# A change to a kernel

A Trainium2 kernel in raw Bass. Each change is traced through the code before it is run; then its result is given, and at the end why.

## The inputs

The reference program's inputs, by name, type and shape:

~~~text
L0_attn_x: float32 [4, 512, 128]
L0_attn_wq: float32 [128, 128]
L0_attn_wk: float32 [128, 128]
L0_attn_wv: float32 [128, 128]
L0_attn_wo: float32 [128, 128]
L0_ffn_wqkv: float32 [2, 128, 1536]
L0_ffn_q_scale: float32 [2, 64]
L0_ffn_k_scale: float32 [2, 64]
L0_ffn_wo: float32 [2, 512, 128]
L0_ffn_ln_g: float32 [2, 128]
L0_ffn_ln_b: float32 [2, 128]
L0_ffn_w1: float32 [2, 128, 682]
L0_ffn_b1: float32 [2, 682]
L0_ffn_w2: float32 [2, 341, 128]
L0_ffn_b2: float32 [2, 128]
L1_attn_w_qkv: float32 [128, 6144]
L1_attn_w_out: float32 [1024, 128]
L1_ffn_router_w: float32 [128, 8]
L1_ffn_router_b: float32 [8]
L1_ffn_W1: float32 [8, 128, 512]
L1_ffn_b1: float32 [8, 512]
L1_ffn_W2: float32 [8, 512, 128]
L1_ffn_b2: float32 [8, 128]
L2_attn_time_mix_k: float32 [1, 1, 128]
L2_attn_time_mix_v: float32 [1, 1, 128]
L2_attn_time_mix_r: float32 [1, 1, 128]
L2_attn_time_decay: float32 [128]
L2_attn_time_first: float32 [128]
L2_attn_Wk: float32 [128, 128]
L2_attn_Wv: float32 [128, 128]
L2_attn_Wr: float32 [128, 128]
L2_attn_Wo: float32 [128, 128]
L2_ffn_Wr: float32 [8, 128]
L2_ffn_Wqkv: float32 [8, 128, 384]
L2_ffn_Wo: float32 [8, 128, 128]
L3_attn_norm_w: float32 [128]
L3_attn_norm_b: float32 [128]
L3_attn_W_in: float32 [256, 128]
L3_attn_b_in: float32 [256]
L3_attn_A: float32 [256, 16]
L3_attn_B_ssm: float32 [256, 16]
L3_attn_C_ssm: float32 [256, 16]
L3_attn_W_out: float32 [128, 256]
L3_attn_b_out: float32 [128]
L3_ffn_gate_w: float32 [64, 128]
L3_ffn_w_gate: float32 [64, 96, 128]
L3_ffn_w_up: float32 [64, 96, 128]
L3_ffn_w_down: float32 [64, 128, 96]
~~~

## The kernel

This version passes the check below. Parts that the changes do not touch are left out, as marked.

~~~python
from contextlib import ExitStack
import concourse.bass as bass
from concourse import mybir
from concourse.alu_op_type import AluOpType as ALU
ACT = mybir.ActivationFunctionType
AX = mybir.AxisListType.X
F32 = mybir.dt.float32
BF16 = mybir.dt.bfloat16
U32 = mybir.dt.uint32
P = 128
B, S, D = 4, 512, 128
TB = S // P
NT = B * TB
EPS = 1e-5
NEG = -1e30
class Chain:
    def __init__(self, eng, sem, base=0):
        self.eng, self.sem, self.base, self.n = eng, sem, base, 0
    def __call__(self, ins):
        self.n += 1
        return ins.then_inc(self.sem, 1)
    def wait(self, back=0):
        self.eng.wait_ge(self.sem, self.base + self.n - back)
class LayerNorm:
    STEPS = 2 * TB + 5
    def __init__(self, nc, ctx, name, core):
        sb = nc.sbuf_tensor
# ... lines 28 to 37 left out
    def vector(self, dve, n, src, dst):
        self.statistics(dve, n, src)
        self.finish(dve, n, src, dst)
    def statistics(self, dve, n, src):
        step = Chain(dve, self.step, n * self.STEPS)
        for t in range(TB):
            step(dve.bn_stats(self.stats[:, t, :], src(t)))
        step.wait()
        dve.memset(self.corr[:, 0:1], 0.0)
        for t in range(TB):
            step(dve.bn_aggr(self.mv[:, t, :], self.stats[:, t, :]))
        step.wait()
        step(dve.tensor_scalar(self.spread[:, :], self.mv[:, :, 1], EPS, None, ALU.add))
    def finish(self, dve, n, src, dst):
        step = Chain(dve, self.step, n * self.STEPS + 2 * TB + 1)
        dve.wait_ge(self.rooted, n + 1)
        step(dve.tensor_tensor(self.corr[:, :], self.guess[:, :], self.guess[:, :], ALU.mult))
        step.wait()
        step(dve.tensor_tensor(self.corr[:, :], self.corr[:, :], self.spread[:, :], ALU.mult))
        step.wait()
        step(dve.tensor_scalar(self.corr[:, :], self.corr[:, :], -0.5, 1.5, ALU.mult, ALU.add))
        step.wait()
        step(dve.tensor_tensor(self.rstd[:, :], self.corr[:, :], self.guess[:, :], ALU.mult))
        step.wait()
        assert step.n == self.STEPS - 2 * TB - 1
        for t in range(TB):
            dve.tensor_scalar(dst(t), src(t), self.mv[:, t, 0:1], self.rstd[:, t:t + 1],
                              ALU.subtract, ALU.mult).then_inc(self.ready, 1)
    def root(self, pool, n):
        pool.wait_ge(self.step, n * self.STEPS + 2 * TB + 1)
        pool.tensor_tensor(self.guess[:, :], self.spread[:, :], self.minus_half, ALU.pow).then_inc(self.rooted, 1)
class Core:
    def __init__(self, nc, ctx, dram):
        self.nc, self.dram, self.w = nc, dram, {}
        def sb(name, shape, dt=F32):
            return ctx.enter_context(nc.sbuf_tensor(name, shape, dt))
        self.sb = sb
        self.X = sb("X", [P, NT + TB, D])
        self.cf = sb("const_f32", [P, CONST_COLS])
        self.ident = self.cf[:, C_IDENT:C_IDENT + P]
        self.minus_half = self.cf[:, C_HALF:C_HALF + TB]
        self.ones_row = self.cf[0:1, C_ONES:C_ONES + P]
        self.identb = sb("ident_bf16", [P, P], BF16)
        self.causal = sb("causal_bf16", [P, P], BF16)
        self.band = sb("band_bf16", [P, 64 + P], BF16)
        self.pair_mask = sb("pair_mask_bf16", [P, P], BF16)
        self.arena = sb("arena", [P, ARENA])
        self.x_loaded = ctx.enter_context(nc.semaphore("x_loaded"))
        self.const_loaded = ctx.enter_context(nc.semaphore("const_loaded"))
        self.stored = ctx.enter_context(nc.semaphore("stored"))
        self.n_loads = {}
        self.of_layer = []
        self.loaded = {}
        self.ctx = ctx
    def semaphore(self, ctx, name):
        sem = ctx.enter_context(self.nc.semaphore(name))
        self.of_layer.append(sem)
        return sem
    def retire(self):
        sems, self.of_layer = self.of_layer, []
        with self.nc.Block() as block:
            @block.gpsimd
            def _(pool):
                for sem in sems:
                    pool.sem_clear(sem)
    def load(self, eng, stage, dst, src):
        if stage not in self.loaded:
            self.loaded[stage] = self.ctx.enter_context(self.nc.semaphore(f"{stage}_weights"))
            self.n_loads[stage] = 0
        self.n_loads[stage] += 16
        eng.dma_start(dst, src).then_inc(self.loaded[stage], 16)
    def wait_weights(self, eng, stage):
        eng.wait_ge(self.loaded[stage], self.n_loads[stage])
def turn(pe, core, ln, n, xn, ps, turned):
    for t in range(TB):
        pe.wait_ge(ln.ready, n * TB + t + 1)
        last = pe.transpose(ps[:, t * P:(t + 1) * P], xn[:, t, :], core.ident)
    last.then_inc(turned, 1)
def add_to_stream(dve, core, b, ps, done):
# ... lines 117 to 122 stand in the diff
        def sem(name):
            return core.semaphore(ctx, "L2a_" + name)
# ... lines 125 to 155 stand in the diff
            def _(sp):
# ... lines 157 to 275 stand in the diff
        def sb(name, shape, dt=F32):
            return ctx.enter_context(nc.sbuf_tensor("L3a_" + name, shape, dt))
        def sem(name):
            return core.semaphore(ctx, "L3a_" + name)
        ln = LayerNorm(nc, ctx, "L3a_ln", core)
        w = core.w["L3a"]
        xo = sb("xo", [P, TB, D])
        xn = sb("xn", [P, TB, D])
        xT = sb("xT", [P, S])
        hT = sb("hT", [P, CH, S])
        decay = sb("decay", [NS, S])
        drive = sb("drive", [NS, S])
        states = sb("states", [NS, S])
        yT = sb("yT", [P, CH, S])
        psT, psA, psU, psY = (ctx.enter_context(nc.psum_tensor("L3a_ps" + c, [P, S], F32)) for c in "TAUY")
        psH = ctx.enter_context(nc.psum_tensor("L3a_psH", [P, CH, S], F32))
        turned, xt_ready, h_done, h_ready, au_done, rates_ready = (
            sem(n) for n in ("turned", "xt_ready", "h_done", "h_ready", "au_done", "rates_ready"))
        vec, states_ready, yt_done, yt_ready, out_done, added = (
            sem(n) for n in ("vec", "states_ready", "yt_done", "yt_ready", "out_done", "added"))
        VEC = 2
        nw, nb = w["cols"][:, 0:1], w["cols"][:, 1:2]
        with nc.Block() as block:
            @block.gpsimd
            def _(pool):
                ln.root(pool, 0)
                ln.root(pool, 1)
                with pool.Fori(0, B) as b:
                    ln.root(pool, b * 2 + 2)
                    ln.root(pool, b * 2 + 3)
            @block.scalar
            def _(act):
                core.wait_weights(act, "L3a")
                with act.Fori(0, B) as b:
                    act.wait_ge(turned, b + 1)
                    act.activation(xT[:, :], psT[:, :], ACT.Identity, bias=nb, scale=nw).then_inc(xt_ready, 1)
                    for c in range(CH):
                        act.wait_ge(h_done, b * CH + c + 1)
                        act.activation(hT[:, c, :], psH[:, c, :], ACT.Identity,
                                       bias=w["cols"][:, 2 + c:3 + c]).then_inc(h_ready, 1)
                    act.wait_ge(au_done, b + 1)
                    act.activation(decay[:, :], psA[0:NS, :], ACT.Tanh, scale=0.5).then_inc(rates_ready, 1)
                    act.activation(drive[:, :], psU[0:NS, :], ACT.Copy).then_inc(rates_ready, 1)
                    for c in range(CH):
                        act.wait_ge(yt_done, b * CH + c + 1)
                        act.activation(yT[:, c, :], psH[:, c, :], ACT.Copy).then_inc(yt_ready, 1)
            @block.tensor
            def _(pe):
                core.wait_weights(pe, "L3a")
                with pe.Fori(0, B) as b:
                    for t in range(TB):
                        pe.wait_ge(ln.ready, b * 2 * TB + TB + t + 1)
                        last = pe.transpose(psT[:, t * P:(t + 1) * P], xn[:, t, :], core.ident)
                    last.then_inc(turned, 1)
                    pe.wait_ge(xt_ready, b + 1)
                    for c in range(CH):
                        pe.matmul(psH[:, c, :], w["in"][:, c * P:(c + 1) * P], xT[:, :],
# ... lines 333 to 343 left out
                    for t in range(TB):
                        o = psY[:, t * P:(t + 1) * P]
# ... lines 346 to 350 left out
            def _(dve):
                def normalise_twice(b, tokens):
                    ln.vector(dve, b * 2, tokens, lambda t: xo[:, t, :])
                    dve.wait_ge(ln.ready, b * 2 * TB + TB)
                    ln.vector(dve, b * 2 + 1, lambda t: xo[:, t, :], lambda t: xn[:, t, :])
                normalise_twice(0, lambda t: core.X[:, t, :])
                with dve.Fori(0, B) as b:
                    c = Chain(dve, vec, b * VEC)
                    x = core.X[:, bass.ds(b * TB, TB), :]
                    c(dve.tensor_tensor(x, x, xo[:, :, :], ALU.add))
                    c.wait()
                    dve.wait_ge(turned, b + 1)
                    normalise_twice(b + 1, lambda t: core.X[:, b * TB + TB + t, :])
# ... lines 364 to 369 left out
                    add_to_stream(dve, core, b, psY[:, :], added)
                    dve.wait_ge(added, b + 1)
                    assert c.n == VEC
def layer1_ffn(nc, core):
    E, FC = 8, 4
    STATS_AT, NORM_AT, TURN_AT, ROUTE_AT, CHOOSE_AT, GATES_AT = 1, 2, 3, 4, 5, 6
    with ExitStack() as ctx:
        def sb(name, shape, dt=F32):
            return ctx.enter_context(nc.sbuf_tensor("L1f_" + name, shape, dt))
        def sem(name):
            return core.semaphore(ctx, "L1f_" + name)
        ln = LayerNorm(nc, ctx, "L1f_ln", core)
        w = core.w["L1f"]
        xn = sb("xn", [P, TB, D])
        xT = sb("xT", [P, S])
# ... lines 385 to 388 left out
        first = sb("first", [P, TB, E])
# ... lines 390 to 398 left out
        psT, psL = (ctx.enter_context(nc.psum_tensor("L1f_ps" + c, [P, S], F32)) for c in "TL")
        psH = ctx.enter_context(nc.psum_tensor("L1f_psH", [P, FC, S], F32))
        psY = ctx.enter_context(nc.psum_tensor("L1f_psY", [P, 2, S], F32))
        names = ("turned xt_ready xt_moved logits_done vec margin_ready exp_ready gates_ready gates_moved gates_turned "
                 "gatesT_ready bias_done bias_added h_done h_ready y_done y_used").split()
        (turned, xt_ready, xt_moved, logits_done, vec, margin_ready, exp_ready, gates_ready, gates_moved, gates_turned,
         gatesT_ready, bias_done, bias_added, h_done, h_ready, y_done, y_used) = (sem(n) for n in names)
        VEC = 17
        order = core.cf[:, C_ORDER8:C_ORDER8 + E].unsqueeze(1).to_broadcast([P, TB, E])
        with nc.Block() as block:
            @block.gpsimd
            def _(pool):
                ln.root(pool, 0)
                with pool.Fori(0, B) as b:
                    ln.root(pool, b + 1)
            @block.scalar
            def _(act):
                core.wait_weights(act, "L1f")
                def copy_tokens(b):
                    act.wait_ge(turned, b + 1)
                    act.activation(xT_next[:, :], psT[:, :], ACT.Copy).then_inc(xt_ready, 1)
# ... lines 420 to 425 left out
                def exp_of_margin(b):
                    act.wait_ge(margin_ready, b + 1)
                    act.activation(e21[:, :], e21[:, :], ACT.Exp).then_inc(exp_ready, 1)
                copy_tokens(0)
# ... lines 430 to 432 left out
                with act.Fori(0, B) as b:
                    for e in range(E):
                        for f in range(FC):
                            rectify(b, e + 1, f)
                        if e == TURN_AT:
                            copy_tokens(b + 1)
# ... lines 439 to 441 left out
            def _(pe):
                core.wait_weights(pe, "L1f")
                def route(b):
                    pe.wait_ge(xt_ready, b + 1)
# ... lines 446 to 450 left out
                def expand(b, e, tokens, first=False):
                    for f in range(FC):
                        if not first:
                            pe.wait_ge(h_ready, (b * E + e - 1) * FC + f + 1)
                        pe.matmul(psH[:, f, :], w["W1"][:, e % E, f * P:(f + 1) * P], tokens[:, :],
                                  start=True, stop=True).then_inc(h_done, 1)
                def contract(b, e):
# ... lines 458 to 460 left out
                    for t in range(TB):
                        for f in range(FC):
                            last = pe.matmul(psY[:, e % 2, t * P:(t + 1) * P], hT[:, e % 2, f, t * P:(t + 1) * P],
                                             w["W2"][:, e, f, :], start=f == 0, stop=f == FC - 1)
                    last.then_inc(y_done, 1)
                turn(pe, core, ln, 0, xn, psT, turned)
                route(0)
                expand(0, 0, xT_next, first=True)
                with pe.Fori(0, B) as b:
                    for e in range(E):
                        if e == 0:
                            pe.wait_ge(xt_moved, b + 1)
                        expand(b, e + 1, xT if e + 1 < E else xT_next)
                        if e == 0:
                            pe.wait_ge(gates_moved, b + 1)
                            for t in range(TB):
                                last = pe.transpose(psT[0:E, t * P:(t + 1) * P], gates[:, t, :], core.ident)
# ... lines 478 to 485 left out
                        if e == TURN_AT:
                            turn(pe, core, ln, b + 1, xn, psT, turned)
# ... lines 488 to 491 left out
            def _(dve):
                def choose(b):
                    c = Chain(dve, vec, b * VEC)
                    dve.wait_ge(logits_done, b + 1)
                    c(dve.tensor_copy(logits[:, :, :], psL[:, 0:TB * E].rearrange("p (t e) -> p t e", t=TB)))
                    for k, chosen in enumerate((first, second)):
# ... lines 498 to 513 left out
                    dve.tensor_tensor(e21[:, :], best[:, 1, :], best[:, 0, :], ALU.subtract).then_inc(margin_ready, 1)
                    return c.n
                def weigh(b, n):
                    c = Chain(dve, vec, b * VEC + n)
# ... lines 518 to 520 left out
                    c(dve.reciprocal(g1[:, :], g2[:, :]))
                    c.wait()
                    c(dve.tensor_tensor(g2[:, :], g1[:, :], e21[:, :], ALU.mult))
                    c(dve.tensor_tensor(first[:, :, :], first[:, :, :],
# ... lines 525 to 538 left out
                dve.wait_ge(xt_ready, 1)
                dve.tensor_copy(xT[:, :], xT_next[:, :]).then_inc(xt_moved, 1)
                move_gates(0)
                with dve.Fori(0, B) as b:
                    def next_tokens(t):
                        return core.X[:, b * TB + TB + t, :]
                    dve.wait_ge(gates_turned, b + 1)
                    dve.tensor_copy(gatesT[:, :], psT[0:E, :]).then_inc(gatesT_ready, 1)
                    dve.wait_ge(gates_moved, b + 1)
                    for e in range(E):
# ... lines 549 to 568 left out
                        if e == GATES_AT:
                            weigh(b + 1, chain)
                            dve.wait_ge(h_done, (b * E + E) * FC)
                            dve.tensor_copy(xT[:, :], xT_next[:, :]).then_inc(xt_moved, 1)
# ... lines 573 to 580 left out
def layer0_attn(nc, core):
# ... lines 582 to 597 left out
    with ExitStack() as ctx:
        def sb(name, shape, dt=F32):
            return ctx.enter_context(nc.sbuf_tensor("L0a_" + name, shape, dt))
        def sem(name):
            return core.semaphore(ctx, "L0a_" + name)
        ln = LayerNorm(nc, ctx, "L0a_ln", core)
        w = core.w["L0a"]
        xn = sb("xn", [P, TB, D])
        xT = sb("xT", [P, S])
        rot = sb("rot", [P, 2, S])
        part = sb("part", [P, 2, S])
# ... lines 609 to 626 left out
        psR = ctx.enter_context(nc.psum_tensor("L0a_psR", [P, 2, S], F32))
        psA = ctx.enter_context(nc.psum_tensor("L0a_psA", [P, 2, S], F32))
        psB = ctx.enter_context(nc.psum_tensor("L0a_psB", [P, 2, S], F32))
        (setup, values_laid, filled, emptied, rot_ready, leading, left, parts_ready, q_picked, k_picked, q_ready,
         k_ready, scores_done, max_ready, max_split, max_turned, max_rows, keyed_done, probs_ready, inv_ready) = (
            sem(n) for n in (
                "setup values_laid filled emptied rot_ready leading left parts_ready q_picked k_picked q_ready "
                "k_ready scores_done max_ready max_split max_turned max_rows keyed_done probs_ready inv_ready").split())
        SETUP = 4
# ... lines 636 to 642 left out
        with nc.Block() as block:
# ... lines 644 to 647 left out
            def _(act):
                def copy_tokens(count):
                    act.wait_ge(filled, count + 1)
                    act.activation(xT[:, :], psO[:, :], ACT.Copy).then_inc(emptied, 1)
                def copy_values(count, half):
                    act.wait_ge(filled, count + 1)
                    act.activation(v[half][:, :, :, 0:DH], psO[:, :].rearrange("p (t h d) -> p t h d", t=TB, h=H),
                                   ACT.Copy).then_inc(emptied, 1)
                def copy_sums(count):
                    act.wait_ge(filled, count + 1)
                    act.activation(o_heads[:, :], psO[:, :], ACT.Copy).then_inc(emptied, 1)
                def leading_part(b, half, j, i):
# ... lines 660 to 663 left out
                    act.activation(parts[:, half, j, i, :], (part if i else rot)[:, j, :],
                                   ACT.Copy).then_inc(leading, 1)
                def stack_queries(b, n):
                    act.wait_ge(q_picked, b * H + n + 1)
                    act.activation(q_stack[0:ROWS, n % KEEP, :], psR[0:ROWS, 0, :], ACT.Copy).then_inc(q_ready, 1)
                def step(b, half, n):
# ... lines 670 to 682 left out
                    act.activation(q_stack[ROWS:ROWS + PARTS, n % KEEP, :], psM[ROWS:ROWS + PARTS, :],
                                   ACT.Copy).then_inc(max_rows, 1)
                    stack_queries(b, n + STACK)
                    if n == 0:
                        act.wait_ge(emptied, fills(b, "tokens"))
                    if n >= PSLOTS and (n - PSLOTS) % PER == 0:
                        act.wait_ge(filled, fills(b, f"sums {(n - PSLOTS) // PER}") + 1)
                    for u in range(NU):
                        act.wait_ge(keyed_done, (b * H + n) * NU + u + 1)
                        act.activation(probs[:, n % PSLOTS, unit_at[u]:unit_at[u] + unit_width_t(u)],
                                       psB[:, (n * NU + u) % 2, 0:unit_width_t(u)], ACT.Exp).then_inc(probs_ready, 1)
# ... lines 694 to 703 left out
                with act.Fori(0, B // 2) as pair:
                    for half in range(2):
# ... lines 706 to 709 left out
                        act.wait_ge(filled, fills(b, "out turned") + 1)
                        act.activation(oT[:, :], psO[:, :], ACT.Copy).then_inc(emptied, 1)
            @block.tensor
            def _(pe):
# ... lines 714 to 808 left out
                pe.wait_ge(setup, SETUP)
# ... lines 810 to 866 left out
            def _(dve):
# ... lines 868 to 930 left out
                with dve.Fori(0, B // 2) as pair:
                    for half in range(2):
                        b = pair * 2 + half
                        def next_tokens(t):
                            return core.X[:, (pair * 2 + half + 1) * TB + t, :]
# ... lines 936 to 963 left out
def layer1_attn(nc, core):
    H = 8
    SCALE = float(D) ** -0.5
    KINDS = 4
    AU, VU, AC, VO = range(KINDS)
# ... lines 969 to 972 left out
    with ExitStack() as ctx:
        def sb(name, shape, dt=F32):
            return ctx.enter_context(nc.sbuf_tensor("L1a_" + name, shape, dt))
        def sem(name):
            return core.semaphore(ctx, "L1a_" + name)
        ln = LayerNorm(nc, ctx, "L1a_ln", core)
        w = core.w["L1a"]
        xn = sb("xn", [P, TB, D])
        xT = sb("xT", [P, S])
# ... lines 982 to 989 left out
        sums = sb("sums", [P, TB])
# ... lines 991 to 994 left out
        psJ = ctx.enter_context(nc.psum_tensor("L1a_psJ", [P, 2, S], F32))
        psD = ctx.enter_context(nc.psum_tensor("L1a_psD", [P, S], F32))
        psS = ctx.enter_context(nc.psum_tensor("L1a_psS", [P, NU, S], F32))
        psP = ctx.enter_context(nc.psum_tensor("L1a_psP", [P, S], F32))
# ... lines 999 to 1010 left out
        VEC = 8
        FOLDS = 3 * H // TB
        after = core.cf[:, C_AFTER:C_AFTER + P].unsqueeze(1).to_broadcast([P, TB, P])
        with nc.Block() as block:
# ... lines 1015 to 1020 left out
            def _(act):
                def evacuate(b, h, kind):
                    act.wait_ge(proj_done, (b * H + h) * KINDS + kind + 1)
                    act.activation(proj[:, h % RING, kind, :], psJ[:, kind % 2, :], ACT.Copy,
                                   scale=SCALE if kind == AC else 1.0).then_inc(proj_ready, 1)
# ... lines 1026 to 1043 left out
                def copy_tokens(b):
                    act.wait_ge(turned, b + 1)
                    act.activation(xT_next[:, :], psP[:, :], ACT.Copy).then_inc(xt_ready, 1)
# ... lines 1047 to 1074 left out
            def _(pe):
                core.wait_weights(pe, "L1a")
                def project(b, h, kind, first=False):
                    if not (first and kind < 2):
                        pe.wait_ge(proj_ready, (b * H + h) * KINDS + kind - 1)
                    weights = (w["qkv"][:, h % H, W_VU, :] if kind == VU else
                               folded[:, (AU, AC, VO).index(kind), h % H, :])
                    ps = psJ[:, kind % 2, :]
                    if kind in (VU, VO):
                        for t in range(TB):
                            last = pe.matmul(ps[:, t * P:(t + 1) * P], tokens_of(h)[:, t * P:(t + 1) * P], weights,
                                             start=True, stop=True)
                    else:
                        last = pe.matmul(ps, weights, tokens_of(h)[:, :], start=True, stop=True)
                    last.then_inc(proj_done, 1)
# ... lines 1090 to 1173 left out
            def _(dve):
# ... lines 1175 to 1191 left out
                with dve.Fori(0, B) as b:
                    def next_tokens(t):
                        return core.X[:, b * TB + TB + t, :]
# ... lines 1195 to 1229 left out
def layer0_ffn(nc, core):
# ... lines 1231 to 1233 left out
    CH = (HID + P - 1) // P
    last_rows = HID - (CH - 1) * P
    K = WIN + P
    QK_SCALE = 8.0
# ... lines 1238 to 1240 left out
    KINDS = [(1, t) for t in range(TB)] + [(0, t) for t in range(TB)]
    NQK = len(KINDS)
    NPOOL = NQK - 2
    with ExitStack() as ctx:
        def sb(name, shape, dt=F32):
            return ctx.enter_context(nc.sbuf_tensor("L0f_" + name, shape, dt))
        def sem(name):
            return core.semaphore(ctx, "L0f_" + name)
        ln = LayerNorm(nc, ctx, "L0f_ln", core)
# ... lines 1250 to 1257 left out
        root = sb("root", [P, 2, TB, H])
# ... lines 1259 to 1262 left out
        part = sb("part", [P, 2, S])
# ... lines 1264 to 1268 left out
        sums = sb("sums", [P, TB, H])
# ... lines 1270 to 1276 left out
        gated = qk[:, 1, 0:CH, :]
        psS = ctx.enter_context(nc.psum_tensor("L0f_psS", [P, 4, S], F32))
        psP = ctx.enter_context(nc.psum_tensor("L0f_psP", [P, 2, S], F32))
        psO = ctx.enter_context(nc.psum_tensor("L0f_psO", [P, S], F32))
        psX = ctx.enter_context(nc.psum_tensor("L0f_psX", [P, S], F32))
# ... lines 1282 to 1291 left out
        VEC = 2 * 20
# ... lines 1293 to 1302 left out
        with nc.Block() as block:
# ... lines 1304 to 1333 left out
            def _(act):
# ... lines 1335 to 1342 left out
                with act.Fori(0, B) as b:
                    for l in range(DEPTH):
# ... lines 1345 to 1358 left out
                        for m in range(NQK):
# ... lines 1360 to 1363 left out
                            ps = psX[:, :] if m % 2 else psP[:, t % 2, :]
                            act.activation(qkT[:, 1 - m % 2, :, t * P:(t + 1) * P],
                                           ps.rearrange("p (g k) -> p g k", g=HU), ACT.Copy).then_inc(qkt_ready, 1)
                        for n in range(NU + 3):
                            if n < NU:
# ... lines 1369 to 1374 left out
                                for g in range(HU):
                                    hd, k0 = half * HU + g, first_key(t)
                                    last = act.activation(probs[:, n % 2, g, k0:K],
                                                          scores_of(n)[:, g % 2, g // 2, k0:K], ACT.Exp, bias=bias[:, t, hd:hd + 1],
                                                          scale=inv_norm[:, 0, t, hd:hd + 1],
# ... lines 1380 to 1393 left out
                        act.activation(hT[:, :], psX[:, :], ACT.Identity, bias=w["ln"][:, 2 * l + 1:2 * l + 2],
                                       scale=w["ln"][:, 2 * l:2 * l + 1]).then_inc(ht_ready, 1)
                        for c in range(CH):
                            act.wait_ge(g_done, bl * CH + c + 1)
                            col = w["b1"][0:rows(c), (l * 2 + 1) * CH + c:(l * 2 + 1) * CH + c + 1]
                            ps = psS[:, 3, :] if c == 0 else psP[:, c - 1, :]
# ... lines 1400 to 1402 left out
            def _(pe):
# ... lines 1404 to 1466 left out
                with pe.Fori(0, B) as b:
                    for l in range(DEPTH):
# ... lines 1469 to 1493 left out
                        for m in range(NQK):
# ... lines 1495 to 1506 left out
                            for g in range(HU):
                                ps = psX[:, g * P:(g + 1) * P] if m % 2 else psP[:, t % 2, g * P:(g + 1) * P]
# ... lines 1509 to 1529 left out
                        for c in range(CH):
                            ps = psS[:, 3, :] if c == 0 else psP[:, c - 1, :]
# ... lines 1532 to 1544 left out
            def _(dve):
# ... lines 1546 to 1555 left out
                def inverse(c, bl, j):
                    scale = 1.0 if j else QK_SCALE
# ... lines 1558 to 1569 left out
                with dve.Fori(0, B) as b:
                    ln.vector(dve, b * 3, lambda t: core.X[:, b * TB + t, :], lambda t: x[:, t, :])
                    c = Chain(dve, vec, b * VEC)
                    for l in range(DEPTH):
# ... lines 1574 to 1577 left out
                        for n in range(NQK):
                            j, t = KINDS[n]
                            ps = psS[:, n % 4, :]
# ... lines 1581 to 1662 left out
def layer2_ffn(nc, core):
    E, TOPK = 8, 64
    PAIRS = E // 2
    ROT = 32
    SCALE = float(D) ** -0.5
# ... lines 1668 to 1670 left out
    with ExitStack() as ctx:
        def sb(name, shape, dt=F32):
            return ctx.enter_context(nc.sbuf_tensor("L2f_" + name, shape, dt))
        def sem(name):
            return core.semaphore(ctx, "L2f_" + name)
        ln = LayerNorm(nc, ctx, "L2f_ln", core)
        w = core.w["L2f"]
        xg = sb("xg", [P, NT + TB, G])
        xT = sb("xT", [P, S])
# ... lines 1680 to 1686 left out
        (turned, xt_ready, logits_done, exp_ready, top, angles, rank_turned, rank_ready) = (
            sem(n) for n in "turned xt_ready logits_done exp_ready top angles rank_turned rank_ready".split())
        with ExitStack() as first:
            psT = first.enter_context(nc.psum_tensor("L2f_psT", [P, S], F32))
            psL = first.enter_context(nc.psum_tensor("L2f_psL", [P, S], F32))
            psK = first.enter_context(nc.psum_tensor("L2f_psK", [P, 2, S], F32))
            with nc.Block() as block:
# ... lines 1694 to 1706 left out
                def _(act):
                    core.wait_weights(act, "L2f")
                    for b in range(B):
# ... lines 1710 to 1714 left out
                        act.activation(score[b * BP:b * BP + E, :], psL[b * BP:b * BP + E, :], ACT.Exp,
                                       scale=-1.0).then_inc(exp_ready, 1)
# ... lines 1717 to 1762 left out
        weighted = sb("weighted", [P, TB, E * TOPK])
# ... lines 1764 to 1768 left out
        part = sb("part", [P, 2, PAIRS, 2 * ROT])
        qkT = sb("qkT", [P, 2, S])
        neg_max = sb("neg_max", [P, PAIRS])
        sums = sb("sums", [P, PAIRS])
# ... lines 1773 to 1777 left out
        psA = ctx.enter_context(nc.psum_tensor("L2f_psA", [P, 2, S], F32))
        psQ = ctx.enter_context(nc.psum_tensor("L2f_psQ", [P, PAIRS, S], F32))
        psT = ctx.enter_context(nc.psum_tensor("L2f_psT2", [P, S], F32))
        psS = ctx.enter_context(nc.psum_tensor("L2f_psS", [P, S], F32))
# ... lines 1782 to 1788 left out
        VEC = 8
# ... lines 1790 to 1968 left out
def layer3_ffn(nc, core):
    E, INTER, TOPK, CAP = 64, 96, 8, 32
    T = B * S
    PER = P // CAP
    TILES = E // PER
    ROW = D + E
    TB_BANKS = NT // 4
    with ExitStack() as ctx:
        def sb(name, shape, dt=F32):
            return ctx.enter_context(nc.sbuf_tensor("L3f_" + name, shape, dt))
        def sem(name):
            return core.semaphore(ctx, "L3f_" + name)
        ln = LayerNorm(nc, ctx, "L3f_ln", core)
# ... lines 1982 to 1985 left out
        xT = sb("xT", [P, S])
# ... lines 1987 to 1994 left out
        first = sb("first", [E, CAP])
# ... lines 1996 to 2006 left out
        gate = sb("gate", [P, TILES])
# ... lines 2008 to 2014 left out
        VEC = 12
# ... lines 2016 to 2018 left out
        with ExitStack() as routing:
            psT = routing.enter_context(nc.psum_tensor("L3f_psT", [P, S], F32))
            psL = routing.enter_context(nc.psum_tensor("L3f_psL", [P, S], F32))
            psK = routing.enter_context(nc.psum_tensor("L3f_psK", [P, S], F32))
            psF = routing.enter_context(nc.psum_tensor("L3f_psF", [P, S], F32))
            psN = routing.enter_context(nc.psum_tensor("L3f_psN", [P, S], F32))
            with nc.Block() as block:
# ... lines 2026 to 2086 left out
                def _(dve):
                    core.wait_weights(dve, "L3g")
                    def normalise(b):
                        ln.vector(dve, b, lambda t: core.X[:, b * TB + t, :], lambda t: xg[:, b * TB + t, 0:D])
# ... lines 2091 to 2143 left out
        psG, psH, psU, psY = (ctx.enter_context(nc.psum_tensor("L3f_ps" + c, [P, S], F32)) for c in "GHUY")
# ... lines 2145 to 2299 left out
        core.w[stage] = {}
# ... lines 2301 to 2327 left out
        core = Core(nc, ctx, dram)
        constants_ready = ctx.enter_context(nc.semaphore("constants_ready"))
        place_weights(nc, ctx, core, [stage for stage in WEIGHTS if stage not in EARLY])
# ... lines 2331 to 2372 left out
def lay_out(a):
# ... lines 2374 to 2402 left out
    scale = dh ** -0.5
# ... lines 2404 to 2475 left out
~~~

## The check

Each version is built for the chip and then run in the instruction-level simulator with its race detector on. The run must end, and the outputs must be finite and agree with the reference within bounds. A version can fail by a data race, a semaphore race, a deadlock, NaN or inf, wrong values, a read of memory that it has not written, or a refusal by the build. The simulator fills memory that was never written with NaN and refuses most reads of bytes that still belong to an earlier tile.

## Change 1, to the kernel above

~~~diff
--- before.py
+++ after.py
@@ -117,6 +117,7 @@
     x = core.X[:, bass.ds(b * TB, TB), :]
     dve.tensor_tensor(x, x, ps.rearrange("p (t d) -> p t d", t=TB), ALU.add).then_inc(done, 1)
 def layer2_attn(nc, core):
+    KINDS = 3
     with ExitStack() as ctx:
         def sb(name, shape, dt=F32):
             return ctx.enter_context(nc.sbuf_tensor("L2a_" + name, shape, dt))
@@ -125,31 +126,34 @@
         ln = LayerNorm(nc, ctx, "L2a_ln", core)
         w = core.w["L2a"]
         xn = sb("xn", [P, TB, D])
-        xT = sb("xT", [P, S + 1])
-        mixed = sb("mixed", [P, 3, S])
+        xT = sb("xT", [P, 2, S + 1])
         one_less_mix = sb("one_less_mix", [P, 3])
+        current = sb("current", [P, KINDS, D])
+        previous = sb("previous", [P, KINDS, D])
         neg_decay = sb("neg_decay", [P, 1])
         decay_row = sb("decay_row", [P, S])
-        top = sb("top", [P, S + 1])
-        num = sb("num", [P, S + 1])
-        den = sb("den", [P, S + 1])
-        ww = sb("ww", [P, S])
-        peak = sb("peak", [P, S])
-        diff = sb("diff", [P, 4, S])
-        gate = sb("gate", [P, S])
-        tmp = sb("tmp", [P, S])
-        out_num = sb("out_num", [P, S])
-        out_den = sb("out_den", [P, S])
-        res = sb("res", [P, S])
+        top = sb("top", [P, 2, S + 1])
+        num = sb("num", [P, 2, S + 1])
+        den = sb("den", [P, 2, S + 1])
+        peak = sb("peak", [P, 2, S])
+        diff = sb("diff", [P, 2, 4, S])
+        gate = sb("gate", [P, 2, S])
+        part = sb("part", [P, S])
+        out_num = sb("out_num", [P, 2, S])
+        out_den = sb("out_den", [P, 2, S])
+        res = sb("res", [P, 2, S])
         psT = ctx.enter_context(nc.psum_tensor("L2a_psT", [P, S], F32))
         psY = ctx.enter_context(nc.psum_tensor("L2a_psY", [P, S], F32))
-        psK, psV, psR = (ctx.enter_context(nc.psum_tensor("L2a_ps" + c, [P, S], F32)) for c in "KVR")
-        setup, exp_decay, mixing, banks_used = sem("setup"), sem("exp_decay"), sem("mixing"), sem("banks_used")
-        turned, xt_ready, mixed_ready, projected = sem("turned"), sem("xt_ready"), sem("mixed_ready"), sem("projected")
-        vec, diffs_ready, exps_ready, res_ready, y_ready, added = (
-            sem("vec"), sem("diffs_ready"), sem("exps_ready"), sem("res_ready"), sem("y_ready"), sem("added"))
-        VEC = 13
-        SETUP = 7
+        psR = ctx.enter_context(nc.psum_tensor("L2a_psR", [P, S], F32))
+        psK = ctx.enter_context(nc.psum_tensor("L2a_psK", [P, 2, S], F32))
+        psV = ctx.enter_context(nc.psum_tensor("L2a_psV", [P, 2, S], F32))
+        (setup, exp_decay, turned, xt_ready, k_done, v_done, r_done, vec, top_ready, peak_ready, diffs_ready,
+         last_diff, gate_ready, exps_ready, last_exp, num_ready, den_ready, v_used, pooled, out_num_ready,
+         out_den_ready, gated, inverted, decayed, res_ready, y_ready, added) = (sem(n) for n in (
+             "setup exp_decay turned xt_ready k_done v_done r_done vec top_ready peak_ready diffs_ready "
+             "last_diff gate_ready exps_ready last_exp num_ready den_ready v_used pooled out_num_ready "
+             "out_den_ready gated inverted decayed res_ready y_ready added").split())
+        SETUP = 16
         mix_of, first = w["mix"], w["cols"][:, 1:2]
         with nc.Block() as block:
             @block.sync
@@ -157,119 +161,188 @@
                 load_late_weights(core, sp)
             @block.gpsimd
             def _(pool):
+                def last_difference(b):
+                    pool.wait_ge(peak_ready, b + 1)
+                    if b >= 2:
+                        pool.wait_ge(pooled, (b - 1) * 2)
+                    pool.tensor_tensor(diff[:, b % 2, 2, :], top[:, b % 2, 0:S], peak[:, b % 2, :],
+                                       ALU.subtract).then_inc(last_diff, 1)
+                def output(b):
+                    i = b % 2
+                    pool.wait_ge(last_exp, b + 1)
+                    pool.wait_ge(num_ready, b + 1)
+                    pool.tensor_tensor(part[:, :], diff[:, i, 2, :], num[:, i, 0:S], ALU.mult).then_inc(pooled, 1)
+                    pool.wait_ge(den_ready, b + 1)
+                    if b >= 2:
+                        pool.wait_ge(res_ready, b - 1)
+                    pool.tensor_tensor(out_den[:, i, :], diff[:, i, 2, :], den[:, i, 0:S], ALU.mult).then_inc(pooled, 1)
+                    pool.wait_ge(pooled, b * 2 + 2)
+                    pool.tensor_tensor(out_den[:, i, :], out_den[:, i, :], diff[:, i, 3, :],
+                                       ALU.add).then_inc(out_den_ready, 1)
+                    pool.wait_ge(v_used, b + 1)
+                    pool.tensor_tensor(out_num[:, i, :], out_num[:, i, :], part[:, :],
+                                       ALU.add).then_inc(out_num_ready, 1)
+                    pool.wait_ge(out_num_ready, b + 1)
                 ln.root(pool, 0)
-                with pool.Fori(0, B) as b:
-                    ln.root(pool, b + 1)
+                ln.root(pool, 1)
+                for b in range(B):
+                    last_difference(b)
+                    output(b)
+                    if b + 2 < B:
+                        ln.root(pool, b + 2)
             @block.scalar
             def _(act):
                 core.wait_weights(act, "L2a")
                 act.activation(neg_decay[:, :], w["cols"][:, 0:1], ACT.Exp).then_inc(exp_decay, 1)
                 def copy_tokens(b):
                     act.wait_ge(turned, b + 1)
-                    act.activation(xT[:, 1:S + 1], psT[:, :], ACT.Copy).then_inc(xt_ready, 1)
+                    if b >= 2:
+                        act.wait_ge(r_done, b - 1)
+                    act.activation(xT[:, b % 2, 1:S + 1], psT[:, :], ACT.Copy).then_inc(xt_ready, 1)
+                def exponentials(b):
+                    i = b % 2
+                    for n, j in enumerate((0, 1, 3)):
+                        act.wait_ge(diffs_ready, b * 3 + n + 1)
+                        act.activation(diff[:, i, j, :], diff[:, i, j, :], ACT.Exp).then_inc(exps_ready, 1)
+                    act.wait_ge(last_diff, b + 1)
+                    act.activation(diff[:, i, 2, :], diff[:, i, 2, :], ACT.Exp).then_inc(last_exp, 1)
+                    act.wait_ge(r_done, b + 1)
+                    if b >= 2:
+                        act.wait_ge(gated, b - 1)
+                    act.activation(gate[:, i, :], psR[:, :], ACT.Exp, scale=-1.0).then_inc(gate_ready, 1)
                 copy_tokens(0)
-                with act.Fori(0, B) as b:
-                    act.wait_ge(projected, b + 1)
-                    act.activation(gate[:, :], psR[:, :], ACT.Exp, scale=-1.0).then_inc(exps_ready, 1)
-                    for j in range(4):
-                        act.wait_ge(diffs_ready, b * 4 + j + 1)
-                        act.activation(diff[:, j, :], diff[:, j, :], ACT.Exp).then_inc(exps_ready, 1)
-                    copy_tokens(b + 1)
+                for b in range(B):
+                    exponentials(b)
+                    if b + 1 < B:
+                        copy_tokens(b + 1)
             @block.tensor
             def _(pe):
-                core.wait_weights(pe, "L2a")
+                pe.wait_ge(setup, SETUP)
                 def project(b):
-                    pe.wait_ge(mixed_ready, b + 1)
-                    for j, ps in enumerate((psK, psV, psR)):
-                        last = pe.matmul(ps[:, :], w["kvr"][:, j, :], mixed[:, j, :], start=True, stop=True)
-                    last.then_inc(projected, 1)
-                turn(pe, core, ln, 0, xn, psT, turned)
-                project(0)
-                with pe.Fori(0, B) as b:
-                    turn(pe, core, ln, b + 1, xn, psT, turned)
-                    pe.wait_ge(banks_used, b + 1)
-                    pe.wait_ge(exps_ready, b * 5 + 1)
-                    project(b + 1)
+                    pe.wait_ge(xt_ready, b + 1)
+                    i = b % 2
+                    for j, (ps, done) in enumerate(((psK[:, i, :], k_done), (psV[:, i, :], v_done), (psR[:, :], r_done))):
+                        if j == 0 and b >= 2:
+                            pe.wait_ge(diffs_ready, (b - 1) * 3)
+                        if j == 1 and b >= 2:
+                            pe.wait_ge(v_used, b - 1)
+                        if j == 2 and b >= 1:
+                            pe.wait_ge(gate_ready, b)
+                        pe.matmul(ps, current[:, j, :], xT[:, i, 1:S + 1], start=True, stop=False)
+                        pe.matmul(ps, previous[:, j, :], xT[:, i, 0:S], start=False, stop=True).then_inc(done, 1)
+                def write(b):
                     pe.wait_ge(res_ready, b + 1)
+                    if b >= 1:
+                        pe.wait_ge(added, b)
                     for t in range(TB):
-                        last = pe.matmul(psY[:, t * P:(t + 1) * P], res[:, t * P:(t + 1) * P], w["out"][:, :],
+                        last = pe.matmul(psY[:, t * P:(t + 1) * P], res[:, b % 2, t * P:(t + 1) * P], w["out"][:, :],
                                          start=True, stop=True)
                     last.then_inc(y_ready, 1)
+                for b in range(B):
+                    if b >= 1:
+                        pe.wait_ge(xt_ready, b)
+                    turn(pe, core, ln, b, xn, psT, turned)
+                    project(b)
+                    if b >= 2:
+                        write(b - 2)
+                write(B - 2)
+                write(B - 1)
             @block.vector
             def _(dve):
                 core.wait_weights(dve, "L2a")
+                def tokens(b):
+                    return lambda t: core.X[:, b * TB + t, :]
+                def normal(t):
+                    return xn[:, t, :]
+                def normalise(b):
+                    if b >= 1:
+                        dve.wait_ge(turned, b)
+                    ln.finish(dve, b, tokens(b), normal)
+                def differences(b):
+                    i = b % 2
+                    k, now, before = psK[:, i, :], top[:, i, 1:S + 1], top[:, i, 0:S]
+                    dve.wait_ge(k_done, b + 1)
+                    if b >= 2:
+                        dve.wait_ge(last_diff, b - 1)
+                    dve.tensor_tensor_scan(now, decay_row[:, :], k, -1e30, ALU.add, ALU.max).then_inc(top_ready, 1)
+                    dve.wait_ge(top_ready, b + 1)
+                    if b >= 2:
+                        dve.wait_ge(out_den_ready, b - 1)
+                    dve.tensor_tensor(diff[:, i, 0, :], k, now, ALU.subtract).then_inc(diffs_ready, 1)
+                    dve.scalar_tensor_tensor(out=diff[:, i, 1, :], in0=before, scalar=neg_decay[:, 0:1], in1=now,
+                                             op0=ALU.subtract, op1=ALU.subtract).then_inc(diffs_ready, 1)
+                    dve.scalar_tensor_tensor(out=peak[:, i, :], in0=k, scalar=first, in1=before,
+                                             op0=ALU.add, op1=ALU.max).then_inc(peak_ready, 1)
+                    dve.wait_ge(peak_ready, b + 1)
+                    dve.scalar_tensor_tensor(out=diff[:, i, 3, :], in0=k, scalar=first, in1=peak[:, i, :],
+                                             op0=ALU.add, op1=ALU.subtract).then_inc(diffs_ready, 1)
+                def sums(b):
+                    i = b % 2
+                    c = Chain(dve, vec, b)
+                    dve.wait_ge(v_done, b + 1)
+                    dve.wait_ge(exps_ready, b * 3 + 1)
+                    if b >= 2:
+                        dve.wait_ge(out_num_ready, b - 1)
+                    c(dve.tensor_tensor(res[:, i, :], diff[:, i, 0, :], psV[:, i, :], ALU.mult))
+                    dve.wait_ge(exps_ready, b * 3 + 2)
+                    dve.tensor_tensor_scan(den[:, i, 1:S + 1], diff[:, i, 1, :], diff[:, i, 0, :], 0.0,
+                                           ALU.mult, ALU.add).then_inc(den_ready, 1)
+                    c.wait()
+                    dve.tensor_tensor_scan(num[:, i, 1:S + 1], diff[:, i, 1, :], res[:, i, :], 0.0,
+                                           ALU.mult, ALU.add).then_inc(num_ready, 1)
+                    dve.wait_ge(exps_ready, b * 3 + 3)
+                    dve.tensor_tensor(out_num[:, i, :], diff[:, i, 3, :], psV[:, i, :], ALU.mult).then_inc(v_used, 1)
+                def quotient(b):
+                    i = b % 2
+                    dve.wait_ge(out_den_ready, b + 1)
+                    dve.wait_ge(gate_ready, b + 1)
+                    dve.scalar_tensor_tensor(out=out_den[:, i, :], in0=gate[:, i, :], scalar=1.0, in1=out_den[:, i, :],
+                                             op0=ALU.add, op1=ALU.mult).then_inc(gated, 1)
+                    dve.wait_ge(gated, b + 1)
+                    dve.reciprocal(gate[:, i, :], out_den[:, i, :]).then_inc(inverted, 1)
+                    dve.wait_ge(inverted, b + 1)
+                    dve.wait_ge(out_num_ready, b + 1)
+                    dve.tensor_tensor(res[:, i, :], out_num[:, i, :], gate[:, i, :], ALU.mult).then_inc(res_ready, 1)
+                def add(b):
+                    dve.wait_ge(y_ready, b + 1)
+                    add_to_stream(dve, core, b, psY[:, :], added)
                 c = Chain(dve, setup)
-                c(dve.memset(xT[:, 0:1], 0.0))
-                c(dve.memset(top[:, 0:1], -1e30))
-                c(dve.memset(num[:, 0:1], 0.0))
-                c(dve.memset(den[:, 0:1], 0.0))
+                ln.statistics(dve, 0, tokens(0))
+                for i in range(2):
+                    c(dve.memset(xT[:, i, 0:1], 0.0))
+                    c(dve.memset(top[:, i, 0:1], -1e30))
+                    c(dve.memset(num[:, i, 0:1], 0.0))
+                    c(dve.memset(den[:, i, 0:1], 0.0))
                 c(dve.memset(decay_row[:, :], 0.0))
                 c(dve.tensor_scalar(one_less_mix[:, :], mix_of, -1.0, 1.0, ALU.mult, ALU.add))
+                ln.finish(dve, 0, tokens(0), normal)
+                for j in range(KINDS):
+                    dve.tensor_scalar(current[:, j, :], w["kvr"][:, j, :], mix_of[:, j:j + 1], None,
+                                      ALU.mult).then_inc(setup, 1)
+                dve.wait_ge(setup, 13)
+                for j in range(KINDS):
+                    dve.tensor_scalar(previous[:, j, :], w["kvr"][:, j, :], one_less_mix[:, j:j + 1], None,
+                                      ALU.mult).then_inc(setup, 1)
                 dve.wait_ge(exp_decay, 1)
-                c.wait()
-                c(dve.tensor_scalar(decay_row[:, :], decay_row[:, :], neg_decay[:, 0:1], None, ALU.subtract))
-                c.wait()
-                assert c.n == SETUP
-                def mix(b):
-                    c = Chain(dve, mixing, b * 5)
-                    dve.wait_ge(xt_ready, b + 1)
-                    for j in range(3):
-                        c(dve.tensor_scalar(mixed[:, j, :], xT[:, 0:S], one_less_mix[:, j:j + 1], None, ALU.mult))
-                    for j in range(3):
-                        c.wait(2)
-                        last = dve.scalar_tensor_tensor(out=mixed[:, j, :], in0=xT[:, 1:S + 1],
-                                                        scalar=mix_of[:, j:j + 1], in1=mixed[:, j, :],
-                                                        op0=ALU.mult, op1=ALU.add)
-                        c(last) if j < 2 else last.then_inc(mixed_ready, 1)
-                    assert c.n == 5
-                ln.vector(dve, 0, lambda t: core.X[:, t, :], lambda t: xn[:, t, :])
-                mix(0)
-                with dve.Fori(0, B) as b:
-                    def next_tokens(t):
-                        return core.X[:, b * TB + TB + t, :]
-                    c = Chain(dve, vec, b * VEC)
-                    dve.wait_ge(projected, b + 1)
-                    c(dve.tensor_tensor_scan(top[:, 1:S + 1], decay_row[:, :], psK[:, :], -1e30, ALU.add, ALU.max))
-                    c.wait()
-                    dve.tensor_tensor(diff[:, 0, :], psK[:, :], top[:, 1:S + 1], ALU.subtract).then_inc(diffs_ready, 1)
-                    c(dve.tensor_tensor(tmp[:, :], top[:, 0:S], decay_row[:, :], ALU.add))
-                    c.wait()
-                    dve.tensor_tensor(diff[:, 1, :], tmp[:, :], top[:, 1:S + 1], ALU.subtract).then_inc(diffs_ready, 1)
-                    c(dve.tensor_scalar(ww[:, :], psK[:, :], first, None, ALU.add))
-                    c.wait()
-                    c(dve.tensor_tensor(peak[:, :], ww[:, :], top[:, 0:S], ALU.max))
-                    c.wait()
-                    dve.tensor_tensor(diff[:, 2, :], top[:, 0:S], peak[:, :], ALU.subtract).then_inc(diffs_ready, 1)
-                    dve.tensor_tensor(diff[:, 3, :], ww[:, :], peak[:, :], ALU.subtract).then_inc(diffs_ready, 1)
-                    ln.statistics(dve, b + 1, next_tokens)
-                    dve.wait_ge(exps_ready, b * 5 + 2)
-                    c(dve.tensor_tensor(tmp[:, :], diff[:, 0, :], psV[:, :], ALU.mult))
-                    dve.wait_ge(exps_ready, b * 5 + 3)
-                    c.wait()
-                    c(dve.tensor_tensor_scan(num[:, 1:S + 1], diff[:, 1, :], tmp[:, :], 0.0, ALU.mult, ALU.add))
-                    c(dve.tensor_tensor_scan(den[:, 1:S + 1], diff[:, 1, :], diff[:, 0, :], 0.0, ALU.mult, ALU.add))
-                    dve.wait_ge(exps_ready, b * 5 + 5)
-                    ln.finish(dve, b + 1, next_tokens, lambda t: xn[:, t, :])
-                    dve.tensor_tensor(out_num[:, :], diff[:, 3, :], psV[:, :], ALU.mult).then_inc(banks_used, 1)
-                    c.wait()
-                    c(dve.tensor_tensor(tmp[:, :], diff[:, 2, :], num[:, 0:S], ALU.mult))
-                    c(dve.tensor_tensor(out_den[:, :], diff[:, 2, :], den[:, 0:S], ALU.mult))
-                    c.wait()
-                    dve.wait_ge(banks_used, b + 1)
-                    c(dve.tensor_tensor(out_num[:, :], out_num[:, :], tmp[:, :], ALU.add))
-                    c(dve.tensor_tensor(out_den[:, :], out_den[:, :], diff[:, 3, :], ALU.add))
-                    c.wait()
-                    c(dve.scalar_tensor_tensor(out=out_den[:, :], in0=gate[:, :], scalar=1.0, in1=out_den[:, :],
-                                               op0=ALU.add, op1=ALU.mult))
-                    c.wait()
-                    mix(b + 1)
-                    c(dve.reciprocal(out_den[:, :], out_den[:, :]))
-                    c.wait()
-                    dve.tensor_tensor(res[:, :], out_num[:, :], out_den[:, :], ALU.mult).then_inc(res_ready, 1)
-                    dve.wait_ge(y_ready, b + 1)
-                    add_to_stream(dve, core, b, psY[:, :], added)
-                    dve.wait_ge(added, b + 1)
-                    assert c.n == VEC, c.n
+                dve.tensor_scalar(decay_row[:, :], decay_row[:, :], neg_decay[:, 0:1], None,
+                                  ALU.subtract).then_inc(decayed, 1)
+                ln.statistics(dve, 1, tokens(1))
+                dve.wait_ge(decayed, 1)
+                for b in range(B):
+                    differences(b)
+                    if b + 1 < B:
+                        normalise(b + 1)
+                    if b >= 1:
+                        quotient(b - 1)
+                    sums(b)
+                    if b + 2 < B:
+                        ln.statistics(dve, b + 2, tokens(b + 2))
+                    if b >= 2:
+                        add(b - 2)
+                quotient(B - 1)
+                add(B - 2)
+                add(B - 1)
+                dve.wait_ge(added, B)
 def layer3_attn(nc, core):
     NS, CH = 16, 2
     with ExitStack() as ctx:
~~~

### Trace

1. Hunks in order.
- `KINDS = 3` is added.
- `xT`, `top`, `num`, `den`, `peak`, `diff`, `gate`, `out_num`, `out_den`, `res` gain a 2-slot axis. `mixed`, `ww`, `tmp` go; `current`, `previous`, `part` come.
- PSUM: `psK` and `psV` take 2 banks each; `psT`, `psY`, `psR` take one each.
- Semaphores: a new set of 27, `SETUP = 16`.
- Pool: computes `diff[:, i, 2]`, the products and the sums `out_den`, `out_num`.
- ACT: loops unrolled, exponentials per slot, gate exponential last.
- PE: waits `setup`, uses two accumulating matmuls per kind, and delays `write` by two batches.
- DVE: new setup, `differences`, `sums`, `quotient`, delayed `add`.

2. PSUM space and groups. Banks are 1+1+1+2+2 = 7 of 8. Each `start=True, stop=False` matmul is followed directly by its `start=False, stop=True` partner on the same full bank, so no second group opens inside it. The maths holds: `current` scales the rows of `kvr` by mix and `previous` by one minus mix, with xT columns 1:S+1 and 0:S.

3. Setup count. The chain gives 4*2 memsets, the `decay_row` memset and `one_less_mix`: 10. Three `current` make 13, three `previous` make 16. `dve.wait_ge(setup, 13)` orders `one_less_mix` and the `decay_row` memset before their readers. PE's wait at 16 covers both weight tables and xT column 0. PE no longer waits for the weights itself, but DVE did before incrementing `setup`, so `w["out"]` is covered too. `neg_decay` is covered by `exp_decay`, the new `decay_row` by `decayed`.

4. LayerNorm counts. STEPS = 13. statistics(0) reaches 9, finish(0) 13, statistics(1) 22. `root(1)` waits for 22, which lies after finish(0)'s reads of `guess`. root(2) waits for 35, reached by statistics(2) in DVE trip 0; root(3) waits for 48, reached in trip 1. The counts agree.

5. Does the new order deadlock? Trip 0: differences(0) needs k_done 1; finish(1) needs turned 1 and rooted 2, both available; sums(0) needs exps_ready 1..3. ACT then finishes the gate and copies tokens 1, letting PE project(1) run. Pool output(0) needs sums(0) and then does root(2). Trip 1: finish(2) needs rooted 3, available. Trip 2: PE project(2) needs diffs_ready 3, v_used 1, gate_ready 2; write(0) needs res_ready 1 from quotient(0), trip 1. add(0) needs y_ready 1. Last trip: write(1) needs added 1, from add(0). The tail write(2), write(3) need added 2 and 3, given by add(1) and add(2). No cycle appears.

6. Tokens and turned data. `xn` is rewritten only after turned b. `psT` is rewritten after xt_ready b. `xT[:, b%2]` is rewritten after r_done b-1, and matmuls complete in program order, so the K and V matmuls of batch b-2 are done as well. All three close.

7. `top`, `peak`, `diff` slots at b=2. DVE waits last_diff 1 before the scan, so Pool has read `top` and `peak` of batch 0. It waits out_den_ready 1 before rewriting `diff`, so Pool has read `diff[:, 0, 3]`. Pool's own rewrite of `diff[:, 0, 2]` waits pooled 2. The order (0, 1, 3) of ACT matches the three increments of `diffs_ready`. These hold.

8. Is `gate[:, i]` safe? ACT waits only `gated` b-1, and quotient(b-2) later writes `gate` by `reciprocal` and reads it in the final product. At b=2, gated 1 alone would leave those open. However, the same ACT function already waited diffs_ready 9, from DVE instructions that stand after quotient(0) on the strictly FIFO queue. The reciprocal was moreover waited on through `inverted`. That answers the doubt.

9. `psK` for batch 2 waits diffs_ready 3, whose last increment follows the peak read. `psV` waits v_used 1, after both reads. `psR` waits gate_ready b. `psY` waits added b. Readers therefore leave each bank before PE returns. Each instruction takes at most one PSUM tensor, such as k or `psV` beside SBUF.

10. `num`, `den`, `out_num` at b=2: sums(2) waits out_num_ready 1, Pool's last step for batch 0, before any of its writes. `out_den` on Pool waits res_ready 1. `part` is reused only after Pool waits out_num_ready.

11. `res` now has two uses: temporary in `sums(b)`, `c(dve.tensor_tensor(res[:, i, :], diff[:, i, 0, :], psV[:, i, :], ALU.mult))`, and the output operand that PE reads in `write`: `res[:, b % 2, t * P:(t + 1) * P]`. Does anything hold sums(b) until write(b-2) has read the slot?
- b=0 and 1: no earlier reader.
- b=2, slot 0: quotient(0) filled `res[:, 0]` in DVE trip 1. PE runs turn(2), project(2), then write(0), which reads `res[:, 0]`.
- sums(2) writes `res[:, 0]` after v_done 3, exps_ready 7 and out_num_ready 1. v_done 3 is incremented inside project(2), ahead of write(0).

12. Could another wait cover it indirectly? write(0)'s only signal is y_ready 1, incremented by its last matmul. DVE waits y_ready 1 in add(0), placed after sums(2) in trip 2. In trip 2 before sums(2), DVE waits k_done 3, last_diff 1, out_den_ready 1, turned 3 (turn(2), before write(0)), rooted 4, and quotient(1)'s gate_ready 2 and out_*_ready 2. Later PE signals such as turned 4 come after write(0), but neither ACT's exponentials(2) nor Pool needs them before exps_ready 7. No path exists from write(0) to sums(2).

13. The reverse path is absent as well: write(0) waits only res_ready 1 from trip 1, and `added` only for b≥1. So the DVE write and the PE read of `res[:, 0]` are unordered. At b=3, sums(3) writes `res[:, 1]` after v_done 4 while write(1) follows project(3) on PE: the same hole. If DVE arrives first, batch 0's output would be the temporary product.

14. Weighing: setup, counts, banks and progress all close. The unordered pair on `res` exists on every schedule as a missing edge, whereas wrong values would need a particular timing. The forecast is that the race detector reports a data race on `res` between `sums(2)` on DVE and the matmuls of `write(0)` on PE.

Verdict before the run: it fails with a data race (chance of passing: 5 in 100).

### Result

The version failed with a data race.

~~~text
RaceCondition: Single-core race (core 0)
WRITE(L2a_res) without proper synchronization with prior op READ(L2a_res) which is PE instruction #6537, but this WRITE is only synchronized with PE instructions through #6534.
Prior Instruction I-9827 :  PE Matmult wait:S[L2a_res_ready]>=1 out=[dt.float32@L2a_psY_set:[[512, 128], [1, 128]]] in=[dt.float32@w_L2a_out_set:[[128, 128], [1, 128]], dt.float32@L2a_res_set:[[1024, 128], [1, 128]]] start_tensor_calc=True stop_tensor_calc=True tile_size=(128, 128) tile_position=(0, 0) 
Current Instruction I-10057 : DVE TensorTensor wait:S[L2a_out_num_ready]>=1 out=[dt.float32@L2a_res_set:[[1024, 128], [1, 512]]] in=[dt.float32@L2a_diff_set:[[4096, 128], [1, 512]], dt.float32@L2a_psV_set:[[1024, 128], [1, 512]]] op=AluOpType.mult  update:S[L2a_vec]++1
~~~

## Trying a fix

Steps 11 and 12 found it. PE #6537 is the first matmul of `write(0)`; #6534 is the V matmul behind `v_done` 3, with the R pair between. The current write is the `res` product of `sums(2)`. It needs the `y_ready` count of `write(b - 2)`.

~~~diff
--- before.py
+++ after.py
@@ -284,4 +284,5 @@
                     if b >= 2:
                         dve.wait_ge(out_num_ready, b - 1)
+                        dve.wait_ge(y_ready, b - 1)
                     c(dve.tensor_tensor(res[:, i, :], diff[:, i, 0, :], psV[:, i, :], ALU.mult))
                     dve.wait_ge(exps_ready, b * 3 + 2)
~~~

`y_ready` b-1 comes from the last matmul of `write(b - 2)`, so both reused slots are free. `write(0)` needs only `res_ready` 1; `write(1)` needs `added` 1 from trip 2 and `project(3)`, whose waits are met before `sums(3)`. No cycle or count change results. The remaining risk is a race that this one hid, but the other two-slot buffers recount cleanly. Chance of passing: 91 in 100.

The patched version passed the check.

The run confirms that the awaited `y_ready` closes the fault and that no second fault or deadlock hid behind it in the simulator; the patched version was not run on a chip. The patch cures. It gives up the overlap of `sums(b)` with `write(b - 2)` for b of 2 and 3. A scratch apart from `res`, as `tmp` was, would be another place to mend: `quotient(b)` already stands after `add(b - 2)`.

## Why change 1 failed

The rule comes from the Trainium skill's architecture page: engines run in parallel, and unsynchronised access to the same memory is a real hazard.

On a chip, batch 0's output matmul could therefore read the temporary, depending on timing (not run).

Before the change the product went to `tmp`, and DVE awaited `y_ready` in the same trip that wrote `res`.

The trace in hindsight. The forecast was right. Steps 11 and 12 decided it, and both hold. Recounted: `STEPS` 13, roots at 22, 35 and 48, setup 10, 13 and 16, seven PSUM banks, 27 semaphores.

The result confirms the missing edge at b = 2. The twin pair of step 13, `sums(3)` against `write(1)`, is not in the message and was not run on its own; the same added line covers it, with a wait for `y_ready` 2.

The patched version leaves the handshakes of steps 6 to 9 unchanged. The simulator passed them, which settles nothing about a chip.

To carry over. When a scratch is folded into a reused output buffer whose consumer runs on another engine, list every writer of that slot, temporaries included. Check that the first one is ordered after the consumer's read, by a wait of its own or through a chain of other waits. Here `y_ready` gives that order; a signal raised earlier on the consumer's queue, such as `v_done` 3, does not.
